# Ordering of Vector-engine reads and in-place sums on gathered rows in the per-tile accumulation of a three-layer PNA graph kernel

A Trainium2 kernel in raw Bass, reviewed for correctness before it was run.

## The reference

~~~python
import numpy as np
import jax
import jax.numpy as jnp
def _softmax(x, axis=-1):
    return jax.nn.softmax(x, axis=axis)
def _gelu(x):
    return jax.nn.gelu(x, approximate=True)
def _silu(x):
    return jax.nn.silu(x)
def _sigmoid(x):
    return jax.nn.sigmoid(x)
def _layernorm(x, axis=-1, eps=1e-05):
    m = jnp.mean(x, axis=axis, keepdims=True)
    v = jnp.var(x, axis=axis, keepdims=True)
    return (x - m) / jnp.sqrt(v + eps)
def _scatter_add(tgt, idx, src, axis=0):
    return tgt.at[idx].add(src)
def _segment_sum(src, seg, n):
    return jax.ops.segment_sum(src, seg, n)
kernel_name = 'mk_gnn_resnorm_d1_gnn_r32_9ddcfd'
def setup_inputs(seed: int=0):
    np.random.seed(seed)
    _w = jnp.asarray
    def _rec_inputs():
        import jax
        import jax.numpy as jnp
        _gk = jax.random.key(seed)
        x = -0.000202 + 1 * jax.random.normal(jax.random.fold_in(_gk, 1), (3125, 128), jnp.float32)
        _s = jax.random.randint(jax.random.fold_in(_gk, 2), (25000,), 0, 3125, jnp.int32)
        _d = jax.random.randint(jax.random.fold_in(_gk, 3), (25000,), 0, 3125, jnp.int32)
        _loop = jnp.arange(3125, dtype=jnp.int32)
        src = jnp.concatenate([_s, _d, _loop])
        dst = jnp.concatenate([_d, _s, _loop])
        _o = jnp.argsort(dst, stable=True)
        src = src[_o]
        dst = dst[_o]
        return (x, src, dst)
    x, src, dst = _rec_inputs()
    def _L0_gnn_setup():
        import jax, jax.numpy as jnp
        import numpy as np
        N_NODES = 50000
        N_EDGES = 12500
        D = 128
        NUM_LAYERS = 3
        DELTA = 4.0
        BN_EPS = 1e-05
        LN_EPS = 1e-05
        STD_EPS = 1e-30
        N_AGG = 4
        N_SCAL = 3
        def _pna_layer(h, src, dst, Mw, Mb, Uw, Ub, bn_g, bn_b, mix_w, mix_b):
            N = h.shape[0]
            msg = jnp.concatenate([h[src], h[dst]], axis=-1) @ Mw.T + Mb
            deg = jax.ops.segment_sum(jnp.ones((msg.shape[0],), msg.dtype), dst, num_segments=N)
            s1 = jax.ops.segment_sum(msg, dst, num_segments=N)
            s2 = jax.ops.segment_sum(msg * msg, dst, num_segments=N)
            mx = jax.ops.segment_max(msg, dst, num_segments=N)
            mn = jax.ops.segment_min(msg, dst, num_segments=N)
            degc = deg[:, None]
            mean = s1 / degc
            var = jax.nn.relu(s2 / degc - mean * mean)
            std = jnp.sqrt(var + STD_EPS)
            agg = jnp.concatenate([mx, mn, std, var], axis=-1)
            logd = jnp.log(deg + 1.0)[:, None]
            h_neigh = jnp.concatenate([agg, agg * (logd / DELTA), agg * (DELTA / logd)], axis=-1)
            u = jnp.concatenate([h, h_neigh], axis=-1) @ Uw.T + Ub
            u = u * jnp.sqrt(1.0 / N)
            mu = jnp.mean(u, axis=0)
            v = jnp.mean((u - mu) ** 2, axis=0)
            u = (u - mu) / jnp.sqrt(v + BN_EPS) * bn_g + bn_b
            out = jax.nn.leaky_relu(u @ mix_w.T + mix_b, 0.01)
            return out + h
        key = jax.random.key(seed)
        ks = jax.random.split(key, 8)
        L = NUM_LAYERS
        s = 0.05
        feat = jax.random.normal(ks[0], (N_NODES, D), jnp.float32)
        src = jax.random.randint(ks[1], (N_EDGES,), 0, N_NODES, dtype=jnp.int32)
        dst = jax.random.randint(ks[2], (N_EDGES,), 0, N_NODES, dtype=jnp.int32)
        u_in = (N_AGG * N_SCAL + 1) * D
        Mw = jax.random.normal(ks[3], (L, D, 2 * D), jnp.float32) * s
        Mb = jnp.zeros((L, D), jnp.float32)
        Uw = jax.random.normal(ks[4], (L, D, u_in), jnp.float32) * s
        Ub = jnp.zeros((L, D), jnp.float32)
        bn_g = jnp.ones((L, D), jnp.float32)
        bn_b = jnp.zeros((L, D), jnp.float32)
        mix_w = jax.random.normal(ks[5], (L, D, D), jnp.float32) * s
        mix_b = jnp.zeros((L, D), jnp.float32)
        ln_g = jnp.ones((L, D), jnp.float32)
        ln_b = jnp.zeros((L, D), jnp.float32)
        return dict(feat=feat, src=src, dst=dst, Mw=Mw, Mb=Mb, Uw=Uw, Ub=Ub, bn_g=bn_g, bn_b=bn_b, mix_w=mix_w, mix_b=mix_b, ln_g=ln_g, ln_b=ln_b)
    _L0_gnn_all = _L0_gnn_setup()
    _L0_gnn_in = {k: v for k, v in _L0_gnn_all.items() if k in ('Mw', 'Mb', 'Uw', 'Ub', 'bn_g', 'bn_b', 'mix_w', 'mix_b', 'ln_g', 'ln_b')}
    del _L0_gnn_all
    return {'x': x, 'src': src, 'dst': dst, 'L0_gnn_Mw': _L0_gnn_in['Mw'], 'L0_gnn_Mb': _L0_gnn_in['Mb'], 'L0_gnn_Uw': _L0_gnn_in['Uw'], 'L0_gnn_Ub': _L0_gnn_in['Ub'], 'L0_gnn_bn_g': _L0_gnn_in['bn_g'], 'L0_gnn_bn_b': _L0_gnn_in['bn_b'], 'L0_gnn_mix_w': _L0_gnn_in['mix_w'], 'L0_gnn_mix_b': _L0_gnn_in['mix_b'], 'L0_gnn_ln_g': _L0_gnn_in['ln_g'], 'L0_gnn_ln_b': _L0_gnn_in['ln_b']}
def reference(x, src, dst, L0_gnn_Mw, L0_gnn_Mb, L0_gnn_Uw, L0_gnn_Ub, L0_gnn_bn_g, L0_gnn_bn_b, L0_gnn_mix_w, L0_gnn_mix_b, L0_gnn_ln_g, L0_gnn_ln_b):
    import jax
    import jax.numpy as jnp
    def _L0_gnn_ref(feat, src, dst, Mw, Mb, Uw, Ub, bn_g, bn_b, mix_w, mix_b, ln_g, ln_b):
        import jax, jax.numpy as jnp
        import numpy as np
        N_NODES = 50000
        N_EDGES = 12500
        D = 128
        NUM_LAYERS = 3
        DELTA = 4.0
        BN_EPS = 1e-05
        LN_EPS = 1e-05
        STD_EPS = 1e-30
        N_AGG = 4
        N_SCAL = 3
        def _pna_layer(h, src, dst, Mw, Mb, Uw, Ub, bn_g, bn_b, mix_w, mix_b):
            N = h.shape[0]
            msg = jnp.concatenate([h[src], h[dst]], axis=-1) @ Mw.T + Mb
            deg = jax.ops.segment_sum(jnp.ones((msg.shape[0],), msg.dtype), dst, num_segments=N)
            s1 = jax.ops.segment_sum(msg, dst, num_segments=N)
            s2 = jax.ops.segment_sum(msg * msg, dst, num_segments=N)
            mx = jax.ops.segment_max(msg, dst, num_segments=N)
            mn = jax.ops.segment_min(msg, dst, num_segments=N)
            degc = deg[:, None]
            mean = s1 / degc
            var = jax.nn.relu(s2 / degc - mean * mean)
            std = jnp.sqrt(var + STD_EPS)
            agg = jnp.concatenate([mx, mn, std, var], axis=-1)
            logd = jnp.log(deg + 1.0)[:, None]
            h_neigh = jnp.concatenate([agg, agg * (logd / DELTA), agg * (DELTA / logd)], axis=-1)
            u = jnp.concatenate([h, h_neigh], axis=-1) @ Uw.T + Ub
            u = u * jnp.sqrt(1.0 / N)
            mu = jnp.mean(u, axis=0)
            v = jnp.mean((u - mu) ** 2, axis=0)
            u = (u - mu) / jnp.sqrt(v + BN_EPS) * bn_g + bn_b
            out = jax.nn.leaky_relu(u @ mix_w.T + mix_b, 0.01)
            return out + h
        N = feat.shape[0]
        loops = jnp.arange(N, dtype=src.dtype)
        src_sl = jnp.concatenate([src, loops])
        dst_sl = jnp.concatenate([dst, loops])
        h = feat
        for l in range(NUM_LAYERS):
            h = _pna_layer(h, src_sl, dst_sl, Mw[l], Mb[l], Uw[l], Ub[l], bn_g[l], bn_b[l], mix_w[l], mix_b[l])
            mu = jnp.mean(h, axis=-1, keepdims=True)
            v = jnp.mean((h - mu) ** 2, axis=-1, keepdims=True)
            h = (h - mu) / jnp.sqrt(v + LN_EPS) * ln_g[l] + ln_b[l]
            h = jax.nn.elu(h)
        return h
    x = _layernorm(x + _L0_gnn_ref(x, src, dst, L0_gnn_Mw, L0_gnn_Mb, L0_gnn_Uw, L0_gnn_Ub, L0_gnn_bn_g, L0_gnn_bn_b, L0_gnn_mix_w, L0_gnn_mix_b, L0_gnn_ln_g, L0_gnn_ln_b), axis=-1)
    return x
_drawn_inputs = setup_inputs
def setup_inputs(seed=0):
    import zlib
    import numpy as np
    out = dict(_drawn_inputs(seed))
    spreads = {'L0_gnn_Mb': (0.0, 0.8),
     'L0_gnn_Ub': (0.0, 0.8),
     'L0_gnn_bn_g': (1.0, 0.2),
     'L0_gnn_bn_b': (0.0, 0.1),
     'L0_gnn_mix_b': (0.0, 0.1),
     'L0_gnn_ln_g': (1.0, 0.2),
     'L0_gnn_ln_b': (0.0, 0.1)}
    factors = {}
    for name, (base, spread) in spreads.items():
        noise = np.random.default_rng([zlib.crc32(name.encode()), seed]).standard_normal(out[name].shape)
        drawn = base * np.exp(spread * noise) if base else spread * noise
        out[name] = jnp.asarray(drawn.astype(out[name].dtype))
    for name, factor in factors.items():
        out[name] = (out[name] * factor).astype(out[name].dtype)
    return out
~~~

## The kernel before

This version failed with a data race:

~~~text
RaceCondition: Single-core race (core 0)
WRITE(G) without proper synchronization with prior op READ(G) which is DVE instruction #197, but this WRITE is only synchronized with DVE instructions through #194.
Prior Instruction I-8192 : DVE TensorTensor out=[dt.float32@ps_set+1024:[[4096, 128], [1, 512]]] in=[dt.float32@G_set+4112:[[14392, 128], [257, 4], [1, 128]], dt.float32@G_set+6168:[[14392, 128], [257, 4], [1, 128]]] op=AluOpType.min  update:S[dve_step]++1
Current Instruction I-8193 : DVE TensorTensor out=[dt.float32@G_set+4112:[[14392, 128], [257, 4], [1, 256]]] in=[dt.float32@G_set+4112:[[14392, 128], [257, 4], [1, 256]], dt.float32@G_set+6168:[[14392, 128], [257, 4], [1, 256]]] op=AluOpType.add  update:S[dve_step]++1
~~~

Parts that the change does not touch are left out, as marked.

~~~python
import math
import concourse.bass as bass
from concourse import mybir
from contextlib import ExitStack
FP32 = mybir.dt.float32
BF16 = mybir.dt.bfloat16
I32 = mybir.dt.int32
ALU = mybir.AluOpType
ACT = mybir.ActivationFunctionType
AX = mybir.AxisListType
P = 128
class Signal:
    def __init__(self, sem, per_layer, before=0):
        self.sem, self.per_layer, self.before = sem, per_layer, before
    def at(self, layer, k):
        return layer * self.per_layer + (self.before + k)
class Chain:
    def __init__(self, eng, sem):
        self.eng, self.sem, self.n = eng, sem, 0
    def step(self, ins):
        ins.then_inc(self.sem, 1)
        self.n += 1
# ... lines 23 to 45 left out
def build(nc, x, src, dst, w_p, b_p, w_q, w_h, w_u, w_mix, v_cols, out):
    N, D = x.shape
    L = w_mix.shape[0]
    E = src.shape[0]
    T = -(-N // P)
    NP = T * P
    LAST = N - (T - 1) * P
    PADS = NP - N
    EP, EC = 125, E // 125
    HC = 25
    HCH = EC // HC
    assert EC == HC * HCH and HCH == 17
    PLAN, BEYOND = slot_plan(N, E, T)
    KW = PLAN[T - 1]
    LENT = PLAN[0]
    PLAN[T - 1] = KW - LENT
    assert PADS and PLAN[T - 1] > 0
    FEW = P - 16
    SHARED = {}
# ... lines 65 to 68 left out
    OWN_K = PLAN[T - 1]
# ... lines 70 to 91 left out
    NOV = -(-filled // P)
    OWN = {}
# ... lines 94 to 100 left out
    NL = T - 1 + len(SHARED[T - 1])
    STRIDE = HCH
    LEAD = STRIDE - 1
    WL = KW + LEAD
    NW = -(-(E // STRIDE + 1) // 16) * 16
    SHIFTS = [(16, KW), (8, KW + 7), (4, KW + 3), (2, KW + 1), (1, KW)]
    RW = D + KW + 4
    NODE, DEG, ARCS, START = (KW + i for i in range(4))
    BATCHES = [(0, 3), (3, 7), (7, 12), (12, 18), (18, T)]
    SP_LEN = STRIDE * (NW - 1) + WL
    BINS = -(-(KW + 4) // 4) * 4
    BB = BINS // 2
    assert BB * T <= 512
    GW = 8
    GROUPS, own_slots, shared_slots = [], [], []
    TOP_SHARED = len(SHARED[T - 1])
    EARLY = {6 + 2 * i: (lo, min(lo + GW, TOP_SHARED)) for i, lo in enumerate(range(0, TOP_SHARED, GW))}
    PLAN_T = PLAN[:T - 1] + [OWN_K]
    AT = range(T - 11, T - 3)
    WIDE = range(T - 7, T - 3)
# ... lines 121 to 146 left out
    NG = len(GROUPS)
    R = 7
    W = 2 * D + 1
# ... lines 150 to 156 left out
    AHEAD = [n for n, g in enumerate(GROUPS) if g[1] == -2]
    END = {tile_groups[t][-1]: t for t in range(T)}
    CLOSE = {tile_groups[t][-1]: t for t in range(T - 1)}
    CH = [(max(c - 4, 0), min(4, c)) for c in range(T, 0, -4)]
    NC = len(CH)
    chunk_of = {t: c for c, (t0, nt) in enumerate(CH) for t in range(t0, t0 + nt)}
    tiles_done = [sum(nt for _, nt in CH[:c]) for c in range(NC)]
    BATCH = 4
    PB = [(t, min(BATCH, T - 1 - t)) for t in range(0, T - 1, BATCH)]
    NB = len(PB)
    NZ = 3 * NB + 1
    AR = 4
    DUE = {(b + 2) * BATCH: b for b in range(NB - 2)}
    Z_BANK = (5, 4, 7)
    ORDER = (1, 2, 0)
    INV_N = 1.0 / N
    BN_EPS, LN_EPS, STD_EPS, SLOPE, DELTA = 1e-5, 1e-5, 1e-30, 0.01, 4.0
    ctx = ExitStack()
    with ctx:
        def sb(name, shape, dt=FP32):
            return ctx.enter_context(nc.sbuf_tensor(name, shape, dt))
        def sem(name):
            return ctx.enter_context(nc.semaphore(name))
        src_pad = nc.dram_tensor("src_pad", [SP_LEN], I32).ap()
        windows = nc.dram_tensor("windows", [NW, WL], I32).ap()
        rank_dram = nc.dram_tensor("rows_by_rank", [NP, RW], FP32).ap()
        p0_table = nc.dram_tensor("p_by_node", [NP, W], FP32).ap()
        p_table = nc.dram_tensor("p_by_rank", [NP, 2 * D], FP32).ap()
        scale_dram = nc.dram_tensor("scales_by_rank", [2, NP], FP32).ap()
# ... lines 186 to 233 left out
        G = sb("G", [P, R, GW, W])
# ... lines 235 to 310 left out
        ps = ctx.enter_context(nc.psum_tensor("ps", [P, 8, 512], FP32))
# ... lines 312 to 314 left out
        TURNED = 6
# ... lines 316 to 457 left out
        def _(sp):
# ... lines 459 to 520 left out
            def shared_rows(l):
# ... lines 522 to 526 left out
                for n, (t, _, _, _) in enumerate(GROUPS):
                    if l == L - 1 and n == tile_groups[t][0] and t - 1 in DUE:
                        b = DUE[t - 1]
                        load_input(*PB[b], 3 * b + 3)
                    if not shared_slots[n]:
                        continue
                    if n >= R:
# ... lines 534 to 704 left out
        def _(pe):
# ... lines 706 to 936 left out
            def stage_b(l, next_layer):
                pe.wait_ge(bn_scaled.sem, bn_scaled.at(l, 1))
                for s in range(NC + 2):
# ... lines 940 to 948 left out
                    if s >= 2 and next_layer:
                        project(l, s - 2)
                    if s >= 2 and not next_layer:
                        add_input(l, s - 2)
            for l in range(L):
# ... lines 954 to 956 left out
        def _(act):
# ... lines 958 to 1087 left out
            def stage_b(l, next_layer):
# ... lines 1089 to 1094 left out
                for s in range(NC + 3):
# ... lines 1096 to 1099 left out
                    if s >= 3 and next_layer:
                        project(l, s - 3)
                    if s >= 3 and not next_layer:
                        final_deviation(s - 3)
                    if 0 <= s - 1 < NC:
                        inverse_deviation(l, s - 1)
                    if s >= 3 and not next_layer:
                        final_norm(s - 3)
                    if s < NC:
# ... lines 1109 to 1113 left out
        def _(dve):
            v = nc.vector
            ch = Chain(dve, s_dch)
            TT, TS, STT = v.tensor_tensor, v.tensor_scalar, v.scalar_tensor_tensor
# ... lines 1118 to 1180 left out
            v.tensor_copy(rows_i[:, :, D + DEG], deg[:, :])
            ch.step(v.tensor_copy(rows_i[:, :, D + START], start_i[:, :]))
            def win(i, t0, t1, w, o=0):
                return win_f[:, i, :].rearrange("p (t k) -> p t k", k=WL)[:, t0:t1, o:o + w]
            def per_node(ap, t0, t1, w):
                return ap[:, t0:t1].rearrange("p (t a) -> p t a", a=1).to_broadcast([P, t1 - t0, w])
            def shift_windows(b):
                t0, t1 = BATCHES[b]
                dve.wait_ge(s_wing[b], 16 * (t1 - t0))
                ch.step(v.tensor_copy(win(0, t0, t1, WL), win_i[:, t0:t1, :]))
                for i, (by, w) in enumerate(SHIFTS):
                    ch.wait()
                    ch.step(v.copy_predicated(win(0, t0, t1, w), per_node(bits_i[:, i, :], t0, t1, w),
                                              win(0, t0, t1, w, by)))
                ch.wait()
            shift_windows(0)
            dve.wait_ge(s_const, 5)
            dve.wait_ge(s_places, 1)
            for q in range(2):
                first = 0.0 if q == 0 else place[:, 0, q * BB * T - 1:q * BB * T]
                ch.step(v.tensor_tensor_scan(place[:, 0, q * BB * T:(q + 1) * BB * T],
                                             place[:, 1, q * BB * T:(q + 1) * BB * T],
                                             ps[:, 4 + q, 0:BB * T], first, ALU.mult, ALU.add))
                ch.wait()
            ch.step(TT(over_bins(place[:, 1, :]), over_bins(place[:, 0, :]), ps[:, 2:4, 0:BB * T], ALU.add))
            ch.wait()
            ch.step(TT(place[:, 0, :], place[:, 1, :], hot_bin[:, :, :].rearrange("p b t -> p (b t)"), ALU.mult))
            ch.wait()
            ch.step(v.tensor_reduce(small[:, 4, :], place[:, 0, :].rearrange("p (b t) -> p t b", t=T), AX.X, ALU.add))
            ch.wait()
            v.tensor_copy(rank_i[:, :], small[:, 4, :])
            v.tensor_copy(p_nat[:, :, 2 * D], small[:, 4, :]).then_inc(s_info, 1)
            ch.step(TS(small[:, 1, :], deg[:, :], -1.0, None, ALU.add))
            for b, (t0, t1) in enumerate(BATCHES):
                if b:
                    shift_windows(b)
                else:
                    ch.wait()
                wk = win(1, t0, t1, KW)
                wi = win_i[:, t0:t1, 0:KW].bitcast(FP32)
                slots = slot_no[:, t0:t1, :]
                ch.step(TT(wk, slots, per_node(small[:, 1, :], t0, t1, KW), ALU.is_equal))
                ch.step(TT(wi, win(0, t0, t1, KW), per_node(node_nat, t0, t1, KW), ALU.is_equal))
                ch.wait()
                ch.step(TT(wk, wk, wi, ALU.mult))
                ch.wait()
                ch.step(v.tensor_reduce(small[:, 2, t0:t1], wk, AX.X, ALU.add))
                ch.wait()
                ch.step(TT(arcs_nat[:, t0:t1], deg[:, t0:t1], small[:, 2, t0:t1], ALU.subtract))
                ch.wait()
                ch.step(TT(wk, slots, per_node(arcs_nat, t0, t1, KW), ALU.is_lt))
                ch.step(TT(wi, win(0, t0, t1, KW), per_node(node_nat, t0, t1, KW), ALU.subtract))
                ch.step(v.tensor_copy(rows_i[:, t0:t1, D + ARCS], arcs_nat[:, t0:t1]))
                ch.wait()
                ch.step(TT(wk, wk, wi, ALU.mult))
                ch.wait()
                ch.step(TT(rows_i[:, t0:t1, D:D + KW], wk, per_node(node_nat, t0, t1, KW), ALU.add))
                ch.wait()
                dve.sem_inc(s_ready, 1)
            dve.wait_ge(s_ahead, 16)
            dve.wait_ge(s_infor, 80)
            v.tensor_copy(node_f[:, :], index[:, :, NODE])
            v.tensor_copy(start_r[:, :], index[:, :, START])
            v.tensor_copy(g_r[:, :], index[:, :, ARCS])
            v.tensor_copy(deg_r[:, :], index[:, :, DEG]).then_inc(s_rows, 1)
            ch.step(TT(limits[:, :, :], part_no[:, :].rearrange("p (a b) -> p a b", a=1).to_broadcast([P, 3, NL]),
                       limits[:, :, :], ALU.is_ge))
            ch.wait()
            ch.step(TT(limits[:, 0, :], limits[:, 0, :], limits[:, 1, :], ALU.add))
            ch.wait()
            ch.step(TT(limits[:, 0, :], limits[:, 0, :], limits[:, 2, :], ALU.subtract))
            ch.wait()
            ch.step(TS(limits[:, 1, :], limits[:, 0, :], -1.0, 1.0, ALU.mult, ALU.add))
            ch.wait()
            ch.step(v.tensor_copy(bare[:, 0:T - 1], limits[:, 1, 0:T - 1]))
            ch.step(v.tensor_reduce(bare[:, T - 1:T], limits[:, 1, T - 1:NL], AX.X, ALU.add))
            ch.wait()
            ch.step(TT(plan_sb[:, :], plan_sb[:, :], bare[:, :], ALU.subtract))
            dve.wait_ge(s_rows, 1)
            ch.step(TS(small[:, 0, :], deg_r[:, :], 1.0, None, ALU.add))
            ch.wait()
            ch.step(v.reciprocal(rdeg[:, :], small[:, 0, :]))
            ch.step(TT(small[:, 4, :], plan_sb[:, :], g_r[:, :], ALU.max))
            ch.wait()
            ch.step(TT(self_w[:, :], small[:, 0, :], small[:, 4, :], ALU.subtract))
            ch.wait()
            ch.step(TT(self_w[:, :], self_w[:, :], bare[:, :], ALU.subtract))
            TT(small[:, 3, :], g_r[:, :], plan_sb[:, :], ALU.subtract).then_inc(s_idx, 1)
            dve.wait_ge(s_gT, 1)
            v.tensor_reduce(extra_t[:, :], ps[0:T, 4, 0:P], AX.X, ALU.max).then_inc(s_most, 1)
            dve.wait_ge(s_mostT, 1)
            ch.step(v.memset(small[0:1, 1, :], 1.0))
            ch.step(v.tensor_copy(extra_f[:, 0:T], ps[0:1, 5, 0:T]))
            ch.wait()
            ch.step(TS(extra_f[:, 0:T], extra_f[:, 0:T], 0.0, None, ALU.max))
            ch.wait()
            ch.step(v.tensor_reduce(extra_f[:, T:T + 1], extra_f[:, 0:T], AX.X, ALU.add))
            ch.step(v.tensor_tensor_scan(extra_f[:, T + 1:], small[0:1, 1, :], extra_f[:, 0:T], 0.0,
                                         ALU.mult, ALU.add))
            ch.wait()
            ch.step(TT(extra_f[:, T + 1:], extra_f[:, T + 1:], extra_f[:, 0:T], ALU.subtract))
            ch.wait()
            v.tensor_copy(extra_i[:, :], extra_f[:, :]).then_inc(s_extra, 1)
            dve.wait_ge(s_extra, 1)
            def project(l, c):
                t0, nt = CH[c]
                if c == 0:
                    dve.wait_ge(s_wc, 32 * (l + 2))
                dve.wait_ge(p_ps.sem, p_ps.at(l, c + 1))
                TT(base[:, t0:t0 + nt, TOP, :], ps[:, 4 + c % 2, 0:nt * D].rearrange("p (t d) -> p t d", d=D),
                   (b_p_low if l >= 0 else b_p_sb)[:, :].rearrange("p (t d) -> p t d", t=1).to_broadcast([P, nt, D]),
                   ALU.add).then_inc(p_added.sem, 1)
            for c in range(NC):
                project(-1, c)
            dve.wait_ge(s_lnd, 1)
            ch.step(TS(amp[:, :], amp[:, :], 1.0 / DELTA, None, ALU.mult))
            ch.wait()
            v.reciprocal(att[:, :], amp[:, :]).then_inc(s_scales, 1)
            dve.wait_ge(s_scaleT, 1)
            v.tensor_copy(scale_t[:, :, :], ps[0:T, 7, 0:2 * P].rearrange("p (k n) -> p k n", k=2)).then_inc(s_scalec, 1)
            ch.restart()
            def accumulate(l, n):
                t, j, _, nk = GROUPS[n]
                if n in AHEAD:
                    take_ahead(l, n)
                    return
                if t == T - 1:
                    take_singly(l, n)
                    return
                if j == 0:
                    return
                if j == 1:
                    landed(l, n - 1)
                landed(l, n)
                first = tile_groups[t][0]
                dve.wait_ge(dve_used.sem, dve_used.at(l, first))
                here = G[:, n % R, 0:nk, 0:D]
                rows = G[:, first % R, 0:nk, 0:2 * D]
                if j == 1:
                    ch.step(TT(top[:, 0:nk, :], rows[:, :, 0:D], here, ALU.max))
                    ch.step(TT(low[:, 0:nk, :], rows[:, :, 0:D], here, ALU.min))
                else:
                    ch.wait()
                    ch.step(TT(top[:, 0:nk, :], top[:, 0:nk, :], here, ALU.max))
                    ch.step(TT(low[:, 0:nk, :], low[:, 0:nk, :], here, ALU.min))
                ch.step(TT(rows, rows, G[:, n % R, 0:nk, 0:2 * D], ALU.add))
                if j == 1:
                    own_rows(l, n)
            def landed(l, n):
                dve.wait_ge(gathered[n % R].sem, gathered[n % R].at(l, slot_before[n]))
                if n in brought:
                    dve.wait_ge(brought[n].sem, brought[n].at(l, transfers(n)))
            def take_ahead(l, n):
                t = GROUPS[n][0]
                if n == AHEAD[0]:
                    dve.wait_ge(base_ready.sem, base_ready.at(l, NC))
                    if l == 0:
                        dve.wait_ge(s_firstp, 16 * NC)
                else:
                    dve.wait_ge(dve_used.sem, dve_used.at(l, n))
                dve.wait_ge(gathered[n % R].sem, gathered[n % R].at(l, slot_before[n]))
                nt = own_slots[n]
                sums = base[:, t:t + nt, S1:S2 + 1, :].rearrange("p t a d -> p t (a d)")
                most, least = base[:, t:t + nt, TOP, :], base[:, t:t + nt, LOW, :]
                here = G[:, n % R, :, 0:D]
                TT(sums, sums, G[:, n % R, :, 0:2 * D], ALU.add)
                TT(most, most, here, ALU.max)
                TT(least, least, here, ALU.min).then_inc(dve_used.sem, 1)
            def order_slots():
                dve.wait_ge(rank_kept.sem, rank_kept.at(0, kept_to[tile_groups[AT[-1]][-1]]))
                A, B = sort_a, sort_b
                wide = slice(WIDE[0] - AT[0], WIDE[-1] + 1 - AT[0])
                plain, extra = index[:, AT[0]:AT[-1] + 1, 0:16], index[:, WIDE[0]:WIDE[-1] + 1, 16:18]
                ch.step(v.tensor_copy(A[:, :, 0:16], plain))
                ch.step(v.tensor_copy(A[:, wide, 16:18], extra))
                ch.wait()
                def apart(x, y, above, below):
                    ch.step(TT(above, x, y, ALU.max))
                    ch.step(TT(below, x, y, ALU.min))
                    ch.wait()
                for i in range(2):
                    apart(A[:, wide, i:i + 2], A[:, wide, 16:18], B[:, wide, 0:2], A[:, wide, 16:18])
                    ch.step(v.tensor_copy(A[:, wide, i:i + 2], B[:, wide, 0:2]))
                    ch.wait()
                    if i == 0:
                        apart(A[:, :, 0:8], A[:, :, 8:16], B[:, :, 0:8], A[:, :, 8:16])
                        apart(B[:, :, 0:4], B[:, :, 4:8], A[:, :, 0:4], A[:, :, 4:8])
                        apart(A[:, :, 0:2], A[:, :, 2:4], B[:, :, 0:2], A[:, :, 2:4])
                        apart(B[:, :, 0:1], B[:, :, 1:2], A[:, :, 0:1], A[:, :, 1:2])
                apart(A[:, :, 2:9], A[:, :, 9:16], B[:, :, 0:7], A[:, :, 9:16])
                ch.step(v.tensor_copy(A[:, :, 2:9], B[:, :, 0:7]))
                ch.wait()
                apart(A[:, :, 1:5], A[:, :, 5:9], B[:, :, 0:4], A[:, :, 5:9])
                apart(B[:, :, 0:2], B[:, :, 2:4], A[:, :, 1:3], A[:, :, 3:5])
                apart(A[:, :, 1:2], A[:, :, 2:3], B[:, :, 0:1], A[:, :, 2:3])
                ch.step(v.tensor_copy(A[:, :, 1:2], B[:, :, 0:1]))
                ch.wait()
                for i in range(2):
                    ch.step(v.tensor_reduce(least_of[:, 2 * i:2 * i + 2],
                                            A[:, :, i].rearrange("p (h t) -> p h t", h=2), AX.X, ALU.min))
                ch.step(v.tensor_copy(plain, A[:, :, 0:16]))
                ch.step(v.tensor_copy(extra, A[:, wide, 16:18]))
                ch.wait()
                dve.sem_inc(s_sorted, 1)
            def least_ranks():
                dve.wait_ge(s_leastT, 1)
                v.tensor_reduce(least_t[:, :], ps[0:4, Z_BANK[0], 0:P], AX.X, ALU.min).then_inc(s_least, 1)
            def chunks_needed():
                a, b, c = (need_f[:, i, :] for i in range(3))
                dve.wait_ge(s_leastR, 1)
                ch.step(TS(a, ps[0:1, Z_BANK[0], P:P + 4], -1.0, float(NP - 1), ALU.mult, ALU.add))
                ch.wait()
                ch.step(v.tensor_copy(need_i[:, 0, :], a))
                ch.wait()
                ch.step(TS(need_i[:, 1, :], need_i[:, 0, :], 9, None, ALU.logical_shift_right))
                ch.wait()
                ch.step(v.tensor_copy(a, need_i[:, 1, :]))
                ch.wait()
                ch.step(TS(b, a, NC - 2.5, 32.0, ALU.is_gt, ALU.mult))
                ch.step(TS(c, a, 16.0, 16.0, ALU.mult, ALU.add))
                ch.wait()
                ch.step(TT(b, b, c, ALU.add))
                ch.wait()
                ch.step(TS(a, b, 16.0 * NC, None, ALU.min))
                ch.wait()
                ch.step(TS(b, a, 16.0 * NC, None, ALU.add))
                ch.step(v.tensor_copy(need_i[:, 0, :], a))
                ch.wait()
                ch.step(v.tensor_copy(need_i[:, 1, :], b))
                ch.wait()
                dve.sem_inc(s_need, 1)
            def take_singly(l, n):
                t, j, _, nk = GROUPS[n]
                sums, most, least = (base[:, t, S1:S2 + 1, :].rearrange("p a d -> p (a d)"),
                                     base[:, t, TOP, :], base[:, t, LOW, :])
                into = sums, most, least
                if n in END:
                    dve.wait_ge(agg_turned.sem, agg_turned.at(l, t - AR + 1))
                    dve.wait_ge(var_ready.sem, var_ready.at(l, t - 1))
                    into = tot[:, t % 2, :], agg[:, t % AR, 0:D], agg[:, t % AR, D:2 * D]
                if n in brought:
                    dve.wait_ge(brought[n].sem, brought[n].at(l, transfers(n)))
                else:
                    dve.wait_ge(gathered[n % R].sem, gathered[n % R].at(l, slot_before[n]))
                if nk > 1:
                    of = G[:, n % R, 0:nk, :].rearrange("p k f -> p f k")
                    ch.step(v.tensor_reduce(folded[:, 0:2 * D], of[:, 0:2 * D, :], AX.X, ALU.add))
                    ch.step(v.tensor_reduce(folded[:, 2 * D:3 * D], of[:, 0:D, :], AX.X, ALU.max))
                    ch.step(v.tensor_reduce(folded[:, 3 * D:4 * D], of[:, 0:D, :], AX.X, ALU.min))
                    ch.wait()
                    ch.step(TT(sums, sums, folded[:, 0:2 * D], ALU.add))
                    ch.step(TT(most, most, folded[:, 2 * D:3 * D], ALU.max))
                    low_of = TT(least, least, folded[:, 3 * D:4 * D], ALU.min)
                for i in range(nk if nk == 1 else 0):
                    row = G[:, n % R, i, 0:2 * D]
                    add = TT(into[0], sums, row, ALU.add)
                    if n in END:
                        add.then_inc(summed.sem, 1)
                        TT(into[1], most, row[:, 0:D], ALU.max).then_inc(dve_used.sem, 1)
                        TT(into[2], least, row[:, 0:D], ALU.min).then_inc(low_ready.sem, 1)
                        return
                    ch.step(add)
                    ch.step(TT(into[1], most, row[:, 0:D], ALU.max))
                    low_of = TT(into[2], least, row[:, 0:D], ALU.min)
                low_of.then_inc(dve_used.sem, 1)
                ch.wait()
                dve.wait_ge(dve_used.sem, dve_used.at(l, n + 1))
            def own_rows(l, n):
                t = GROUPS[n][0]
                if t == 0 or chunk_of[t] < chunk_of[t - 1]:
                    dve.wait_ge(base_ready.sem, base_ready.at(l, NC - chunk_of[t]))
                first = tile_groups[t][0]
                at, paired = GROUPS[n][3], GROUPS[first][3] == GROUPS[n][3]
                if paired:
                    at = 0
                    ch.wait()
                row = G[:, first % R, at, 0:2 * D]
                most, least = (top[:, at, :], low[:, at, :]) if paired else (row[:, 0:D], row[:, 0:D])
                assert t or paired
                if t:
                    ch.step(TT(top[:, at, :], most, base[:, t, TOP, :], ALU.max))
                    ch.step(TT(low[:, at, :], least, base[:, t, LOW, :], ALU.min))
                ch.step(TT(row, row, base[:, t, S1:S2 + 1, :].rearrange("p a d -> p (a d)"), ALU.add))
            def borrow(l):
                dve.wait_ge(base_ready.sem, base_ready.at(l, NC))
                dve.wait_ge(lent_moved.sem, lent_moved.at(l, 1))
                if l == 0:
                    dve.wait_ge(s_firstp, 16 * NC)
                rows = base[:, T - 1, S1:S2 + 1, :].rearrange("p a d -> p (a d)")
                ch.step(TT(rows, rows, ps[:, 5, 0:2 * D], ALU.add))
                for i, own, op in ((2, TOP, ALU.max), (3, LOW, ALU.min)):
                    rows = base[:, T - 1, own, :]
                    last = TT(rows, rows, ps[:, 5, i * D:(i + 1) * D], op)
                    ch.step(last) if i == 2 else last.then_inc(borrowed.sem, 1)
                ch.wait()
                dve.wait_ge(borrowed.sem, borrowed.at(l, 1))
            def own_weights(l):
                dve.wait_ge(s_wu, 48 * (l + 1))
                TT(w_sum[:, :], w_u_sb[:, 0, :], w_u_sb[:, 1, :], ALU.add).then_inc(w_summed.sem, 1)
                dve.wait_ge(w_turned.sem, w_turned.at(l, 1))
                v.tensor_copy(w_own[:, D:3 * D], ps[:, 5, D:3 * D])
                TT(w_own[:, 0:D], ps[:, 5, 0:D], w_h_sb[:, :], ALU.add).then_inc(w_ready.sem, 1)
            def extras(l):
                xc = Chain(dve, s_xch)
                valid, pos, new = ex_f[:, 0:1], ex_f[:, 1:2], ex_f[:, 2:3]
                def of_tile(ap, t):
                    return ap[:, bass.ds(t, 1)]
                def of_base(i, k, t):
                    return base[:, bass.ds(t, 1), i:i + k, :].rearrange("p a k d -> p (a k d)")
                got, used = ex_row[:, 0:2 * D], ex_p[:, 0:2 * D]
                total = dve.value_load(extra_i[0:1, T:T + 1], min_val=0, max_val=T * E)
                with dve.If(total > 0):
                    dve.wait_ge(base_ready.sem, base_ready.at(l, NC))
                    if l == 0:
                        dve.wait_ge(s_firstp, 16 * NC)
                    with dve.Fori(0, T) as t:
                        more = dve.value_load(extra_i[0:1, bass.ds(t, 1)], min_val=0, max_val=T * E)
                        ahead = dve.value_load(extra_i[0:1, bass.ds(t + (T + 1), 1)], min_val=0, max_val=T * E)
                        done = dve.snap(l * total + ahead) if l else ahead
                        done_by_rank = dve.snap((l - 1) * total + ahead) if l > 1 else ahead
                        xc.step(v.tensor_copy(ex_k[:, :], of_tile(plan_sb, t)))
                        xc.restart()
                        with dve.If(more > 0):
                            with dve.Fori(0, more) as j:
                                xc.step(TT(valid, ex_k[:, :], of_tile(g_r, t), ALU.is_lt))
                                xc.step(TT(pos, ex_k[:, :], of_tile(start_r, t), ALU.add))
                                xc.wait()
                                xc.step(TT(ex_arc[:, :], pos, valid, ALU.mult))
                                xc.wait()
                                dve.sem_inc(x_arc, 1)
                                dve.wait_ge(x_src, 16 * (done + j) + 16)
                                xc.step(TT(new, ex_src[:, :], of_tile(node_f, t), ALU.subtract))
                                xc.wait()
                                xc.step(TT(new, new, valid, ALU.mult))
                                xc.wait()
                                xc.step(TT(ex_node[:, :], new, of_tile(node_f, t), ALU.add))
                                xc.step(TS(ex_k[:, :], ex_k[:, :], 1.0, None, ALU.add))
                                xc.wait()
                                dve.sem_inc(x_node, 1)
                                dve.wait_ge(x_p, 16 * (done + j) + 16)
                                if l:
                                    xc.step(v.tensor_copy(ex_rank[:, :], ex_row[:, 2 * D:W]))
                                    xc.wait()
                                    dve.sem_inc(x_rank, 1)
                                    dve.wait_ge(x_q, 16 * (done_by_rank + j) + 16)
                                xc.step(TT(of_base(TOP, 1, t), of_base(TOP, 1, t), got[:, 0:D], ALU.max))
                                xc.step(TT(of_base(LOW, 1, t), of_base(LOW, 1, t), got[:, 0:D], ALU.min))
                                xc.step(TS(used, got, valid, None, ALU.mult))
                                xc.wait()
                                xc.step(TT(of_base(S1, 2, t), of_base(S1, 2, t), used, ALU.add))
                                xc.restart()
                        dve.nop()
                    dve.nop()
                dve.nop()
            def close(l, n):
                t = GROUPS[n][0]
                ends = t > 0
                first = tile_groups[t][0]
                n0 = GROUPS[first][3]
                ch.wait()
                if t >= AR:
                    dve.wait_ge(agg_turned.sem, agg_turned.at(l, t - AR + 1))
                if t >= 2:
                    dve.wait_ge(var_ready.sem, var_ready.at(l, t - 1))
                v.tensor_reduce(tot[:, t % 2, :], G[:, first % R, 0:n0, 0:2 * D].rearrange("p k f -> p f k"), AX.X, ALU.add)\
                    .then_inc(summed.sem, 1)
                v.tensor_reduce(agg[:, t % AR, 0:D], top[:, 0:n0, :].rearrange("p k d -> p d k"), AX.X, ALU.max)\
                    .then_inc(dve_used.sem, len(tile_groups[t]))
                least = v.tensor_reduce(agg[:, t % AR, D:2 * D], low[:, 0:n0, :].rearrange("p k d -> p d k"), AX.X, ALU.min)
                if ends:
                    least.then_inc(low_ready.sem, 1)
                else:
                    ch.step(least)
                    ch.wait()
                    dve.wait_ge(dve_used.sem, dve_used.at(l, n + 1))
                if t == 0:
                    lend(l)
            def lend(l):
                most, least = agg[:, 0, 0:D], agg[:, 0, D:2 * D]
                v.tensor_copy(base[0:PADS, 0, TOP, :], most[0:PADS, :])
                v.tensor_copy(base[0:PADS, 0, LOW, :], least[0:PADS, :]).then_inc(lent_extremes.sem, 1)
                dve.wait_ge(lent_extremes.sem, lent_extremes.at(l, 1))
                TT(most, most, base[:, 0, TOP, :], ALU.max)
                TT(least, least, base[:, 0, LOW, :], ALU.min).then_inc(low_ready.sem, 1)
            def variance(l, t):
                dve.wait_ge(mean_sq.sem, mean_sq.at(l, t + 1))
                ch.step(STT(var[:, t % 2, :], tot[:, t % 2, D:2 * D], rdeg[:, t:t + 1], msq[:, t % 2, :],
                            ALU.mult, ALU.subtract))
                ch.wait()
                TS(agg[:, t % AR, 3 * D:4 * D], var[:, t % 2, :], 0.0, None, ALU.max).then_inc(var_ready.sem, 1)
            def combine(l, b):
                t0, nt = PB[b]
                z0, z1, z2 = (ps[:, bank, 0:nt * D].rearrange("p (t d) -> p t d", d=D) for bank in Z_BANK)
                amps, atts = (scale_row[:, k, t0 * P:(t0 + nt) * P].rearrange("p (t d) -> p t d", d=D) for k in range(2))
                U = uT[:, t0:t0 + nt, :]
                if b == 0:
                    dve.wait_ge(s_wa, 32 * (l + 1))
                    dve.wait_ge(s_scaler, 16)
                dve.wait_ge(z_done.sem, z_done.at(l, 3 * b + 3))
                ch.step(TT(U, z1, amps, ALU.mult))
                ch.step(TT(z2, z2, atts, ALU.mult))
                ch.wait()
                ch.step(TT(U, U, z0, ALU.add))
                ch.wait()
                STT(U, z2, v_sb[:, 5:6], U, ALU.add, ALU.add).then_inc(u_ready.sem, 1)
            def combine_last(l):
                t = T - 1
                U, z = u_sb[:, :], ps[:, Z_BANK[1], :]
                dve.wait_ge(z_copied.sem, z_copied.at(l, 1))
                ch.step(STT(U, z[:, D:2 * D], amp[:, t:t + 1], U, ALU.mult, ALU.add))
                ch.wait()
                STT(U, z[:, 2 * D:3 * D], att[:, t:t + 1], U, ALU.mult, ALU.add).then_inc(u_ready.sem, 1)
            def statistics(l, b):
                t0, nt = PB[b]
                dve.wait_ge(u_ready.sem, u_ready.at(l, b + 1))
                if b == 0:
                    ch.step(v.bn_stats(bstats[:, NB + 1, :], uT[:, 0, PADS:P]))
                    t0, nt = t0 + 1, nt - 1
                ch.step(v.bn_stats(bstats[:, b, :], uT[:, t0:t0 + nt, :]))
            def statistics_last(l):
                dve.wait_ge(u_copied.sem, u_copied.at(l, 1))
                ch.step(v.bn_stats(bstats[:, NB, :], uT[:, T - 1, :]))
            def stage_a(l):
                own_weights(l)
                if l:
                    dve.wait_ge(p_stored.sem, p_stored.at(l - 1, 16 * NC))
                dve.sem_inc(s_dturn, 1)
                extras(l)
# ... lines 1609 to 1688 left out
            def stage_b(l, next_layer):
                for s in range(NC + 3):
                    if s >= 3 and next_layer:
                        project(l, s - 3)
                    if s >= 3 and not next_layer:
                        final_statistics(s - 3)
                    if 0 <= s - 2 < NC:
                        elu_plus_one(l, s - 2)
                    if s < NC:
                        leak(l, s)
                    if s >= 3 and not next_layer:
                        final_shift(s - 3)
                    if 0 <= s - 1 < NC:
# ... lines 1702 to 1706 left out
def kernel(x, src, dst, L0_gnn_Mw, L0_gnn_Mb, L0_gnn_Uw, L0_gnn_Ub, L0_gnn_bn_g, L0_gnn_bn_b,
# ... lines 1708 to 1712 left out
    L, D = Mw.shape[0], Mw.shape[1]
# ... lines 1714 to 1722 left out
    args = [nc.dram_tensor(f"in_{k}", a.shape, mybir.dt.from_np(a.dtype), kind="ExternalInput").ap()
            for k, a in arrays.items()]
    out = nc.dram_tensor("out_h", arrays["x"].shape, FP32, kind="ExternalOutput").ap()
# ... lines 1726 to 1729 left out
~~~

## The change

Each tile's gathered neighbour groups are folded on the Vector engine. The first two groups are taken together: their maximum and minimum go straight into `top` and `low` in PSUM, and the sums stay in the first group's slot of `G`. The change makes the engine wait on its own step semaphore between the instructions that read the gathered rows and the addition that overwrites them. This is done in `accumulate`, and in `own_rows` for the case where the tile's own row joins a slot that has no partner.

~~~diff
--- before.py
+++ after.py
@@ -1322,8 +1322,9 @@
                 else:
                     ch.wait()
                     ch.step(TT(top[:, 0:nk, :], top[:, 0:nk, :], here, ALU.max))
                     ch.step(TT(low[:, 0:nk, :], low[:, 0:nk, :], here, ALU.min))
+                ch.wait()
                 ch.step(TT(rows, rows, G[:, n % R, 0:nk, 0:2 * D], ALU.add))
                 if j == 1:
                     own_rows(l, n)
             def landed(l, n):
@@ -1459,8 +1460,10 @@
                 assert t or paired
                 if t:
                     ch.step(TT(top[:, at, :], most, base[:, t, TOP, :], ALU.max))
                     ch.step(TT(low[:, at, :], least, base[:, t, LOW, :], ALU.min))
+                    if not paired:
+                        ch.wait()
                 ch.step(TT(row, row, base[:, t, S1:S2 + 1, :].rearrange("p a d -> p (a d)"), ALU.add))
             def borrow(l):
                 dve.wait_ge(base_ready.sem, base_ready.at(l, NC))
                 dve.wait_ge(lent_moved.sem, lent_moved.at(l, 1))
~~~

## The check

The check is the build for the chip, then a run in the instruction-level simulator with its race detector on. The run must end, and the outputs must be finite and agree with the reference within bounds. The ways it can end:

A. it passes
B. a data race: two accesses to the same memory (SBUF, PSUM or DRAM) that nothing orders, a PSUM bank conflict among them
C. a semaphore race: a wait that different increments can meet, or an increment or clear that is not ordered with a wait and can change what the wait sees
D. deadlock or hang: instructions wait on each other for ever, whether the build finds the cycle, the simulator stops, or the run times out
E. NaN or inf turns up in an output or on the way
F. wrong values: finite, but they differ from the reference by more than the check allows
G. a read of memory that was never written or still holds another tile's data, or an access out of bounds
H. the build refuses the kernel: no space, an operand or instruction that the hardware rules do not allow, or a check of the builder such as low-precision accumulation
I. the chip stops the program with an error

## The review, before the run

**The reported race.** At `j == 1`, the `top` and `low` instructions read `rows[:, :, 0:D]`. The next instruction writes `rows`, which is `G[:, first % R, 0:nk, 0:2*D]`. The report matches: 4112 = 2·8·257 is slot 2, and the write covers 256 columns where the read covered 128. The added `ch.wait()` follows both `ch.step` calls, so the add starts only after both reads have ended. That hazard is closed.

**`own_rows`, paired.** `ch.wait()` follows the add, so `row = G[:, first % R, 0, ...]` is settled. The max and min read `top[:, 0]`, `low[:, 0]` and `base`, not `G`. The final add into `row` therefore has no unordered reader.

**`own_rows`, unpaired.** Here `at = nk`, a row that the instructions over `0:nk` never touch. The max and min read `row[:, 0:D]` and the last add writes all 256 columns, the same hazard as the reported one. The new `if not paired: ch.wait()` closes it. At `t == 0`, `assert t or paired` excludes this branch.

**Groups with `j >= 2`.** A `ch.wait()` opens the branch and covers earlier writes to `top`, `low` and `rows`. These max and min instructions read `top`, `low` and `here`, not `rows`. The new wait is redundant there, and harmless.

**`close`.** It begins with `ch.wait()`, so the reductions see finished sums and extremes. `dve_used` is raised by the second reduction, after the one that reads `G`, so a slot is released only after its last read.

**Counts and hangs.** The change adds no `ch.step`. A wait on the chain's present count is always met by steps already issued ahead of it on the same queue. `dve_used` still rises by `len(tile_groups[t])` per closed tile. A tile's groups stay held until `close`, so a tile needs at most `R = 7` groups; the part shown suggests far fewer.

**Reuse of `top` and `low` by the next tile.** `dve_used.at(l, first)` covers the `top` reduction. The `low` reduction comes one instruction later and, for `t > 0`, raises only `low_ready`. The next `low` write needs some later wait in between. `variance` supplies one (`ch.step(STT...)`, then `ch.wait()`) if it runs between `close` and the next `j == 1`. `close(t)` waits on `var_ready.at(l, t - 1)`, so `variance(t - 2)` must come before it. That suits a call just after each close, but the loop itself is not shown.

**`order_slots`.** This deserves the least trust. `apart(A[:, :, 0:8], A[:, :, 8:16], B[:, :, 0:8], A[:, :, 8:16])` reads `y` in the max, and the next instruction writes the same bytes as `below`, with no wait between. It is a write after read on one engine, the class just reported. One difference is that the read and the write have identical access patterns; the reported pair had 128 against 256 columns. The skip of `j == 0` looks like a local rewrite of `accumulate`, so this routine probably ran cleanly before. No shown line proves that.

**Shapes.** Unpaired use needs the first group to be exactly one larger than the second; otherwise `close` reduces `top` rows nobody wrote. An even split gives this, and the 4-and-4 first tile agrees with one. The splitter is not shown.

**PSUM rules.** `low` at offset 1024 lies in banks 2 and 3, and eight rows of 128 fp32 fit two banks. The PSUM page of the Trainium skill allows a VectorE instruction one tensor input from PSUM. `TT(top, top, here)` and the paired `base` max and min use one each.

**Other `G` users.** The rank is column 256, outside the 256 columns that the sums write. `landed(l, n - 1)` and `landed(l, n)` wait for both gathers and any `brought` rows.

**Numerics.** Waits do not alter values. The fp32 sums keep their order.

A 0.71, B 0.18, C 0.01, D 0.02, E 0.01, F 0.04, G 0.02, H 0.01, I 0.00

Forecast: A

## The result

The version passed the check.

## Why

The two runs shown decide the central point. The earlier version stopped on a write to `G` that no wait ordered after a DVE `min` reading the same rows. The later version differs only by two waits and passes.

**The reported pair.** At `j == 1`, `ch.step(TT(low[:, 0:nk, :], rows[:, :, 0:D], here, ALU.min))` reads 128 columns of the first group's slot. The next instruction, `ch.step(TT(rows, rows, G[:, n % R, 0:nk, 0:2 * D], ALU.add))`, writes 256 columns from the same start. The report fits this: 4112 = 2·8·257 is slot 2, and 6168 is slot 3. The write was ordered only through instruction 194, while the read was 197. Queue order on one engine did not count as an order for this pair.

The added `ch.wait()` stands outside the `if`/`else`, after both readers, and both readers raise the chain's own semaphore through `ch.step`. Placed before the `max`, or only in the `else` branch that already had a wait, it would have left this pair as it was.

**The unpaired own row.** In `own_rows`, `most, least` are `row[:, 0:D]` when `paired` is false. The last addition then writes `row`, columns `0:2 * D`. This is again a narrow read followed by a wide write. `if not paired:` followed by `ch.wait()` orders it. With the test turned round, the paired case would wait for nothing useful and the unpaired case would stay open. No run with only the first wait is shown, so the report does not prove the second one necessary; the code gives the reason for it.

**The paired own row.** Its `max` and `min` read `top`, `low` and `base`, none of which the last addition writes. The earlier `ch.wait()` in the `if paired:` block already settles `row`. No third wait is needed.

**Which semaphore the reader raises.** A chain wait reaches no further than the last step the chain counts; the report's words "through #194", and `lend`, which waits only on its second copy, suggest that it also covers what was issued before that step. `take_singly` shows the contrast: outside the closing group, its last `min` raises `dve_used`, so after `ch.wait()` it adds `dve.wait_ge(dve_used.sem, dve_used.at(l, n + 1))`. In `accumulate` a last reader that raised another semaphore would have needed such a second wait.

**Counts and slot release.** The change adds waits and no steps, so every later chain count is unchanged. Each new wait asks for steps issued before it on the same queue. `close` still raises `dve_used` by `len(tile_groups[t])` on the reduction after the one that reads `G`. The passing run ended, so no new cycle arose.

**What stays open.** `order_slots` has calls to `apart` in which the `min` writes the operand that the preceding `max` read, with no wait between. Read and write patterns there are identical, unlike the reported pair. The pass is consistent with the detector accepting that form, but the call site is among the lines left out and no run isolates it. The order of `variance` between `close` and the next write of `low`, and the code that splits tiles into groups, are also left out. The pass speaks for them only as a whole.

## On a chip

The pass leaves the chip's timing open: the Trainium skill's page on VectorE perf modes reports stale same-engine reads after writes, but measures nothing for a write after a read, the hazard repaired here. The code also has `copy_predicated` in `shift_windows` with its data operand overlapping its output at a shift; that page measured such an overlap going wrong for an fp32 `tensor_copy` in a two-port mode, and nothing shown says how `copy_predicated` behaves. No chip run is shown.

## The review in hindsight

The forecast was right. The deciding step was to follow the reads of the gathered rows in `accumulate` and `own_rows` to the wider in-place addition, in both the paired and the unpaired case, and to see that the unpaired `max` and `min` read `row` itself, a second instance of the reported hazard. The offsets 4112 and 8·257 were worked out and tied to the slot.

The doubt about `order_slots` was fair: it is the same class of hazard, and the difference in access patterns was named without being taken as proof.

One closure was loose. "A tile's groups stay held until `close`, so a tile needs at most `R = 7` groups; the part shown suggests far fewer" has a line behind its first half, the `dve_used` increment in `close`, but none behind the suggestion of far fewer groups, because the grouping code is left out. The change does not touch that count, and the later run ended, so it did not affect the outcome.

## What to carry to other kernels

When a sum is moved into a buffer that earlier instructions on the same engine still read, put a wait after the last reader: the race report above shows that queue order alone was not accepted. Then search for every other place where a narrow slice of that buffer is read and a wider one written, including branches that only some shapes take, since the report above names one pair. Check too that the last reader, or a later compute instruction on the same engine, raises the semaphore on which the wait is made.
